# A change to a kernel

A Trainium2 kernel in Tile for eight cores. Each change is traced through the code before it is run; then its result is given, and at the end why.

## The reference

~~~python
import numpy as np
import jax
import jax.numpy as jnp
def _softmax(x, axis=-1):
    return jax.nn.softmax(x, axis=axis)
def _gelu(x):
    return jax.nn.gelu(x, approximate=True)
def _silu(x):
    return jax.nn.silu(x)
def _sigmoid(x):
    return jax.nn.sigmoid(x)
def _layernorm(x, axis=-1, eps=1e-05):
    m = jnp.mean(x, axis=axis, keepdims=True)
    v = jnp.var(x, axis=axis, keepdims=True)
    return (x - m) / jnp.sqrt(v + eps)
def _scatter_add(tgt, idx, src, axis=0):
    return tgt.at[idx].add(src)
def _segment_sum(src, seg, n):
    return jax.ops.segment_sum(src, seg, n)
kernel_name = 'mk_adj_preln_d1_adj_r2_d2340b'
def setup_float32(seed: int=0):
    np.random.seed(seed)
    _w = jnp.asarray
    def _rec_inputs():
        import jax
        import jax.numpy as jnp
        _gk = jax.random.key(0)
        x = -0.0005207 + 1.001 * jax.random.normal(jax.random.fold_in(_gk, 1), (8192, 128), jnp.float32)
        _a = jax.random.bernoulli(jax.random.fold_in(_gk, 2), 0.000244141, (8192, 8192))
        _a = jnp.logical_or(_a, jnp.swapaxes(_a, -1, -2))
        _a = jnp.logical_or(_a, jnp.eye(8192, dtype=bool))
        _af = _a.astype(jnp.float32)
        _af = _af * jax.random.uniform(jax.random.fold_in(_gk, 3), (8192, 8192), jnp.float32, 0.05, 1)
        adj = _af
        return (x, adj)
    x, adj = _rec_inputs()
    def _L0_gnn_setup():
        import jax, jax.numpy as jnp
        import numpy as np
        N = 4096
        D_IN = 128
        D_OUT = 128
        key = jax.random.key(0)
        k1, k2, k3 = jax.random.split(key, 3)
        x = jax.random.normal(k1, (N, D_IN), dtype=jnp.float32)
        adj = jax.random.uniform(k2, (N, N), dtype=jnp.float32)
        W = jax.random.normal(k3, (D_OUT, D_IN), dtype=jnp.float32) * (1.0 / np.sqrt(D_IN))
        return {'x': x, 'adj': adj, 'W': W}
    _L0_gnn_all = _L0_gnn_setup()
    _L0_gnn_in = {k: v for k, v in _L0_gnn_all.items() if k in ('W',)}
    del _L0_gnn_all
    return {'x': x, 'adj': adj, 'L0_gnn_W': _L0_gnn_in['W']}
def reference_float32(x, adj, L0_gnn_W):
    import jax
    import jax.numpy as jnp
    def _L0_gnn_ref(x, adj, W):
        import jax, jax.numpy as jnp
        import numpy as np
        N = 4096
        D_IN = 128
        D_OUT = 128
        A_hat = adj + jnp.eye(adj.shape[0], dtype=adj.dtype)
        d_inv_sqrt = jnp.sum(A_hat, axis=1) ** (-0.5)
        A_norm = d_inv_sqrt[:, None] * A_hat * d_inv_sqrt[None, :]
        support = x @ W.T
        out = A_norm @ support
        return jax.nn.relu(out)
    h = jnp.maximum(_layernorm(x, axis=-1), 0.0)
    x = x + _L0_gnn_ref(h, adj, L0_gnn_W)
    return x
_drawn_inputs = setup_float32
def setup_float32(seed=0):
    import zlib
    import numpy as np
    out = dict(_drawn_inputs(seed))
    spreads = {}
    factors = {}
    for name, (base, spread) in spreads.items():
        noise = np.random.default_rng([zlib.crc32(name.encode()), seed]).standard_normal(out[name].shape)
        drawn = base * np.exp(spread * noise) if base else spread * noise
        out[name] = jnp.asarray(drawn.astype(out[name].dtype))
    for name, factor in factors.items():
        out[name] = (out[name] * factor).astype(out[name].dtype)
    return out
def setup_inputs():
    return {k: jnp.asarray(v).astype(jnp.bfloat16) for k, v in setup_float32(0).items()}
def reference(**inputs):
    out = reference_float32(**{k: v.astype(jnp.float32) for k, v in inputs.items()})
    return jax.tree.map(lambda v: v.astype(jnp.bfloat16), out)
~~~

## The kernel

This version passes the check below.

~~~python
import concourse.bass as bass
from concourse import mybir
from concourse.libnrt import CoreAddress, get_dma_mask_from_physical, logical_to_physical_core_id
from concourse.masks import make_identity
F32 = mybir.dt.float32
BF = mybir.dt.bfloat16
U32 = mybir.dt.uint32
ACTF = mybir.ActivationFunctionType
ALU = mybir.AluOpType
ENG = mybir.EngineType
N = 8192
D = 128
R = 8
ROWS = N // R
NT = ROWS // 32
CA = [1152] * 2 + [1408] * 2 + [1536] * 14 + [1408] * 12 + [960, 704]
EARLY = 18
F = 4
PIECES = [(0, 0, 128), (1, 0, 128), (2, 0, 128), (3, 0, 64), (3, 64, 128)]
EDGES = [0, 256, 512, 768, 896, 1024]
EPS = 1e-5
UNITS = [2] * 9 + [1] * 14
BUDGET = 1550.0
SLOTS = 9
DEPTH = 6
def input_shard_spec():
    s = ("core_a", "core_b", "hbm")
    return {"x": (s, None), "adj": (s, None)}
def kernel(tc, ins, outs):
    nc = tc.nc
    x, adj, w = ins["x"], ins["adj"], ins["L0_gnn_W"]
    out = outs[0]
    ne = len(UNITS)
    starts = [sum(UNITS[:e]) for e in range(ne)]
    unit_of = [e for e in range(ne) for _ in range(UNITS[e])]
    with (
        tc.sbuf_pool(name="big", bufs=1) as big,
        tc.psum_pool(name="ps", bufs=1) as ps,
    ):
        at = big.tile([128, NT, ROWS], U32, name="at")
        h_all = big.tile([128, NT, 2, D], BF, name="h_all")
        xin = [big.tile([128, 5, 2048], BF, name="xin0"), big.tile([128, 4, 2048], BF, name="xin1")]
        gath = xin[1][:].rearrange("p t x -> p (t x)").rearrange("p (r f z) -> p r f z", r=R, f=F)
        d_sq = [big.tile([128, UNITS[e], 2], F32, name=f"d_sq{e}") for e in range(ne)]
        d_out = [big.tile([128, UNITS[e], 2], F32, name=f"d_out{e}") for e in range(ne)]
        zt = [big.tile([128, 4, D], BF, name=f"zt{k}") for k in range(4)]
        ident = big.tile([128, 128], F32, name="ident")
        identb = big.tile([128, 128], BF, name="identb")
        sel = big.tile([128, 32], BF, name="sel")
        sel2 = big.tile([128, 2, 128], BF, name="sel2")
        zero = big.tile([128, 512], BF, name="zero")
        xp = big.tile([128, 8, D], BF, name="xp")
        xn = big.tile([128, F, 2 * D], BF, name="xn")
        hs = big.tile([128, 8, D], BF, name="hs")
        st = big.tile([128, 8, 6], F32, name="st")
        mv = big.tile([128, 8, 2], F32, name="mv")
        rs = big.tile([128, 8], F32, name="rs")
        nb = big.tile([128, 8], F32, name="nb")
        wsb = big.tile([128, D], BF, name="wsb")
        wt = big.tile([128, D], BF, name="wt")
        pa = big.tile([128, NT], F32, name="pa")
        pt = big.tile([128, NT], BF, name="pt")
        pd = big.tile([128, NT], F32, name="pd")
        junk_a = big.tile([128, max(CA)], BF, name="junk_a")
        junk_d = big.tile([128, 1024], BF, name="junk_d")
        d32 = big.tile([16, 2, 32], F32, name="d32")
        tmp = big.tile([128, D], BF, name="tmp")
        xs = big.tile([128, D], BF, name="xs")
        d_nat = big.tile([128, F, 2], F32, name="d_nat")
        oT = junk_a[:, 0:ROWS]
        o_sb = gath[:, 0]
        acc = [ps.tile([128, 512], F32, name=f"acc{k}") for k in range(5)]
        y0, ca, cb = [ps.tile([128, 512], F32, name=f"y{k}") for k in range(3)]
        y = [y0, ca, cb, acc[0], acc[1], acc[2]]
        with (
            tc.collective(
                replica_groups=[list(range(R))],
                shared_outs=[h_all[:], gath],
                sems=ne + 2 * len(PIECES),
            ) as cc,
            tc.manual_schedule(),
        ):
            make_identity(nc, ident[:])
            xv = x.rearrange("(g c a e) d -> c g a (e d)", g=8, c=4, a=16)
            def load_x(c, eng):
                eng.dma_start(xp[:, 2 * c : 2 * c + 2, :].rearrange("p e d -> p (e d)"), xv[c])
            def load_half(t, h):
                nc.sync.dma_start(
                    xin[0][64 * h : 64 * h + 64, t, :],
                    adj[32 * t : 32 * t + 32, 4096 * h : 4096 * h + 4096].rearrange("b (q x) -> q b x", q=2),
                )
            load_x(0, nc.scalar)
            load_x(2, nc.scalar)
            load_half(0, 0)
            load_x(1, nc.sync)
            load_half(0, 1)
            load_x(3, nc.sync)
            load_half(1, 0)
            load_half(1, 1)
            nc.vector.memset(zero[:], 0.0)
            def slots(t, n):
                k = t % SLOTS
                return xin[0][:, k : k + n, :] if k < 5 else xin[1][:, k - 5 : k - 5 + n, :]
            def slot(t):
                return slots(t, 1)[:, 0, :]
            loads = []
            def load(t0, n):
                xt = slots(t0, n)
                for q in range(4):
                    d = nc.sync.dma_start(
                        xt[32 * q : 32 * q + 32],
                        adj[32 * t0 : 32 * t0 + 32 * n, 2048 * q : 2048 * q + 2048].rearrange(
                            "(t b) x -> b t x", b=32
                        ),
                    )
                    if len(loads) >= DEPTH:
                        tc.add_manual_dep(
                            d.ins,
                            loads[-DEPTH],
                            mybir.DependencyInfo(mybir.DependencyClass.Sync, mybir.DependencyReason.DATA),
                            reason="bounds the queue the broadcasts share",
                        )
                    loads.append(d.ins.name)
            def sums_a(t, ca):
                nc.scalar.activation(
                    out=junk_a[:, 0:ca], in_=slot(t)[:, 0:ca], func=ACTF.Copy, accum_out=pa[:, t : t + 1]
                )
            def sums_d(t, ca):
                v = slot(t)
                n = (2048 - ca) // 2
                nc.vector.scalar_tensor_tensor(
                    out=junk_d[:, 0:n],
                    in0=v[:, ca : ca + n],
                    scalar=1.0,
                    in1=v[:, ca + n : 2048],
                    op0=ALU.mult,
                    op1=ALU.add,
                    accum_out=pd[:, t : t + 1],
                )
            def flip(t):
                nc.vector.transpose(
                    out=at[:, :, 32 * t : 32 * t + 32],
                    in_=slot(t).bitcast(U32).rearrange("p (s c a) -> p c s a", s=2, a=16),
                )
            def layernorm():
                for k in range(8):
                    nc.vector.bn_stats(out=st[:, k, :], in_=xp[:, k, :])
                for k in range(8):
                    nc.vector.bn_aggr(out=mv[:, k, :], in_=st[:, k, :])
                nc.vector.tensor_scalar(
                    out=rs[:], in0=mv[:, :, 1], scalar1=EPS, scalar2=None, op0=ALU.add
                )
                nc.scalar.activation(out=rs[:], in_=rs[:], func=ACTF.Sqrt)
                nc.vector.reciprocal(out=rs[:], in_=rs[:])
                nc.vector.scalar_tensor_tensor(
                    out=nb[:], in0=mv[:, :, 0], scalar=-1.0, in1=rs[:], op0=ALU.mult, op1=ALU.mult
                )
                for k in range(4):
                    nc.scalar.activation(
                        out=hs[:, k, :], in_=xp[:, k, :], func=ACTF.Relu, scale=rs[:, k : k + 1], bias=nb[:, k : k + 1]
                    )
                for k in range(4, 8):
                    nc.gpsimd.tensor_scalar(
                        out=hs[:, k, :],
                        in0=xp[:, k, :],
                        scalar1=rs[:, k : k + 1],
                        scalar2=nb[:, k : k + 1],
                        op0=ALU.mult,
                        op1=ALU.add,
                    )
                nc.gpsimd.tensor_scalar(out=hs[:, 4:8, :], in0=hs[:, 4:8, :], scalar1=0.0, scalar2=None, op0=ALU.max)
            rowsum_ps = {}
            def rows(e):
                lo = 32 * (starts[e] // 8)
                return slice(lo, lo + 32)
            def total(e, eng):
                s = slice(starts[e], starts[e] + UNITS[e])
                eng.tensor_tensor(out=pt[:, s], in0=pa[:, s], in1=pd[:, s], op=ALU.add)
            def combine(e):
                p = (ca, cb)[e % 2][:, 0 : 2 * UNITS[e]].rearrange("p (t e) -> p t e", e=2)
                s = slice(starts[e], starts[e] + UNITS[e])
                for par in range(2):
                    nc.tensor.matmul(p[:, :, par], lhsT=sel2[:, par, :], rhs=pt[:, s], start=True, stop=True)
                rowsum_ps[e] = p
            def root(e):
                r = rows(e)
                nc.scalar.activation(out=d_sq[e][r], in_=rowsum_ps[e][r], func=ACTF.Sqrt, bias=1.0)
            def invert(e):
                r = rows(e)
                nc.vector.reciprocal(out=d_out[e][r], in_=d_sq[e][r])
            def send(e):
                s, n = starts[e], UNITS[e]
                g, k = s // 4, 2 * (s % 4)
                r = rows(e)
                z = zt[e % 4][:, 0 : 2 * n, :]
                dv = d_out[e][r].rearrange("p t e -> p (t e)").unsqueeze(2).to_broadcast([32, 2 * n, D])
                eng = nc.vector if e == ne - 1 else nc.gpsimd
                eng.tensor_tensor(out=z[r], in0=hs[r, k : k + 2 * n, :], in1=dv, op=ALU.mult)
                inc = cc.remote_dma_broadcast_einops(
                    h_all[:, s : s + n].rearrange("p t e d -> p (t e d)"),
                    z[16 * g : 16 * g + 16].rearrange("p k d -> p (k d)"),
                    remote_sem=cc.sems[e],
                    repeat="R a f -> S (R a) f",
                )
                cc.wait_inc(cc.sems[e], inc, acquire=[h_all[:, s : s + n]])
            atb = at[:].rearrange("p c i -> p (c i)").bitcast(BF).rearrange("p (c i e) -> p c e i", c=NT, e=2)
            def mm(c, par, i0, i1, stop=False):
                while i0 < i1:
                    bank = max(b for b in range(5) if EDGES[b] <= i0)
                    hi = min(i1, EDGES[bank + 1])
                    nc.tensor.matmul(
                        acc[bank][:, i0 - EDGES[bank] : hi - EDGES[bank]],
                        lhsT=h_all[:, c, par, :],
                        rhs=atb[:, c, par, i0:hi],
                        start=False,
                        stop=stop,
                        skip_group_check=True,
                    )
                    i0 = hi
            upto = [0] * ne
            def run(je, hi):
                lo = upto[je]
                if hi > lo:
                    for k in range(UNITS[je]):
                        for par in range(2):
                            mm(starts[je] + k, par, lo, hi)
                    upto[je] = hi
            def main(top, hi, budget):
                jobs = sorted(range(top + 1), key=lambda j: (j > top - 1, upto[j]))
                for je in jobs:
                    if budget <= 0:
                        break
                    cols = hi - upto[je]
                    if cols <= 0:
                        continue
                    each = max(0.53 * cols, 27.0) * 2 * UNITS[je]
                    if each > budget:
                        cols = max(64, int(cols * budget / each) // 32 * 32)
                        cols = min(cols, hi - upto[je])
                    budget -= max(0.53 * cols, 27.0) * 2 * UNITS[je]
                    run(je, upto[je] + cols)
            def fill(hi, budget=1e9, n=ne - 1):
                for je in sorted(range(n), key=lambda j: (upto[j], j)):
                    if budget <= 0:
                        break
                    budget -= max(0.53 * (hi - upto[je]), 0.0) * 2 * UNITS[je]
                    run(je, max(hi, upto[je]))
            dps = {}
            def own_sums(f, e):
                p = (cb, ca)[e % 2][0:16, 64:96]
                s = slice(16 * f, 16 * f + 16)
                nc.tensor.matmul(p, lhsT=pt[:, s], rhs=sel[:], start=True, stop=True)
                dps[f] = p
            def own_degrees(h):
                nc.scalar.activation(out=d32[:, h, :], in_=dps[h], func=ACTF.Sqrt, bias=1.0)
                nc.vector.reciprocal(out=d32[:, h, :], in_=d32[:, h, :])
            def spread(h, eng):
                for k in range(2):
                    eng.dma_start(d_nat[:, 2 * h + k, :], d32[8 * k : 8 * k + 8, h, :])
            def self_term(e):
                s = starts[e]
                for k in range(2 * UNITS[e]):
                    o = 32 * (s + k // 2) + k % 2
                    bank = max(b for b in range(5) if EDGES[b] <= o)
                    nc.tensor.matmul(
                        acc[bank][:, o - EDGES[bank] : o - EDGES[bank] + 31 : 2],
                        lhsT=zt[e % 4][:, k, :],
                        rhs=identb[:, 16 * (s // 4) : 16 * (s // 4) + 16],
                        start=False,
                        stop=False,
                        skip_group_check=True,
                    )
            nc.scalar.activation(out=rs[0:1, 0:1], in_=zero[0:1, 0:1], func=ACTF.Sqrt)
            for t in range(2, SLOTS):
                load(t, 1)
                if t == 2:
                    nc.sync.dma_start(wsb[:], w[:, :])
            nc.gpsimd.tensor_copy(identb[:], ident[:])
            nc.gpsimd.tensor_add(sel[:], ident[:, 0:32], ident[:, 32:64])
            nc.gpsimd.tensor_add(sel[:], sel[:], ident[:, 64:96])
            nc.gpsimd.tensor_add(sel[:], sel[:], ident[:, 96:128])
            for k in range(4):
                nc.gpsimd.memset(zt[k][:], 0.0)
            tp = y0[:].bitcast(BF).rearrange("p (k d) -> p k d", k=8)
            nc.tensor.transpose(tp[:, 0, :], wsb[:], identb[:])
            for k in range(5):
                nc.tensor.matmul(acc[k][:, 0:256], lhsT=zero[:, 0:128], rhs=zero[:, 0:256], start=True, stop=False, skip_group_check=True)
            layernorm()
            for par in range(2):
                nc.vector.tensor_copy(
                    sel2[:, par, :].rearrange("p (g a) -> p g a", g=8),
                    sel[:, par::2].unsqueeze(1).to_broadcast([128, 8, 16]),
                )
            nc.scalar.copy(out=wt[:], in_=tp[:, 0, :])
            pending = None
            selfs = 0
            for t in range(NT):
                e = unit_of[t]
                solo = UNITS[e] == 1
                last = t == NT - 1
                if last:
                    root(pending)
                    invert(pending)
                sums_a(t, CA[t])
                sums_d(t, CA[t])
                if t < NT - 2:
                    flip(t)
                if solo and not last:
                    total(e, nc.gpsimd)
                if pending is not None:
                    if not last:
                        root(pending)
                        invert(pending)
                    send(pending)
                    pending = None
                if t == 27:
                    own_degrees(0)
                if t + SLOTS < NT:
                    load(t + SLOTS, 1)
                if t == NT - 2:
                    nc.sync.dma_start(xn[:], x.rearrange("(f p u) d -> p f (u d)", f=F, u=2))
                    spread(0, nc.sync)
                if t == starts[e] + UNITS[e] - 1:
                    if last or not solo:
                        total(e, nc.vector)
                    combine(e)
                    if last:
                        own_sums(1, e)
                    if e == ne - 1:
                        root(e)
                        invert(e)
                        send(e)
                    else:
                        pending = e
                    if last:
                        own_degrees(1)
                        spread(1, nc.sync)
                        flip(t - 1)
                        flip(t)
                if t == 25:
                    own_sums(0, e)
                top = max([j for j in range(ne) if starts[j] + UNITS[j] - 1 <= t - (2 if t > EARLY + 2 else 3)], default=-1)
                if last:
                    fill(512, n=ne - 2)
                    fill(512)
                    for j in range(selfs, ne):
                        self_term(j)
                    fill(768, 500.0)
                else:
                    ie = e if t == starts[e] + UNITS[e] - 1 else e - 1
                    hi = min(32 * (starts[ie] + UNITS[ie]), ROWS - 64) if ie >= 0 else 0
                    main(top, hi, {NT - 4: 1300.0, NT - 3: 1800.0, NT - 2: 700.0}.get(t, BUDGET if t < 22 else 1800.0))
                    while starts[selfs] + UNITS[selfs] - 1 <= t - (2 if solo else 1):
                        self_term(selfs)
                        selfs += 1
            def pre(f):
                j = ne - 1
                for k in range(UNITS[j]):
                    for par in range(2):
                        mm(starts[j] + k, par, EDGES[f], EDGES[f + 1], stop=k == UNITS[j] - 1 and par == 1)
            def copy(f):
                (nc.vector.tensor_copy if f == 4 else nc.scalar.copy)(
                    out=oT[:, EDGES[f] : EDGES[f + 1]], in_=acc[f][:, 0 : EDGES[f + 1] - EDGES[f]]
                )
            def bank(f, u):
                return y[{(0, 1): 2, (4, 1): 5}.get((f, u), f)]
            def residual():
                nc.tensor.matmul(bank(4, 0)[:, 0:D], lhsT=identb[:], rhs=xs[:], start=True, stop=False, skip_group_check=True)
            def post(f):
                q, lo, hi = PIECES[f]
                for u in range(2):
                    nc.tensor.matmul(
                        bank(f, u)[:, D * u : D * u + D], lhsT=oT[:, 256 * q + u : 256 * q + 256 : 2], rhs=wt[:],
                        start=(u == 0 or f == 0) if f < 4 else u == 1, stop=u == 1 or f in (0, 4), skip_group_check=True,
                    )
            def finish(f):
                q, lo, hi = PIECES[f]
                split = f in (0, 4)
                for u in (1, 0) if split else (0, 1):
                    c = slice(D * u, D * u + D)
                    yu, d = bank(f, u)[lo:hi, c], d_nat[lo:hi, q, u : u + 1]
                    o, xu = o_sb[lo:hi, q, c], xn[lo:hi, q, c]
                    if split and u == 1:
                        nc.scalar.activation(out=tmp[lo:hi], in_=yu, func=ACTF.Relu, scale=d)
                    elif f == 4:
                        nc.vector.scalar_tensor_tensor(out=o, in0=yu, scalar=d, in1=xu, op0=ALU.mult, op1=ALU.max)
                    else:
                        nc.vector.scalar_tensor_tensor(out=o, in0=yu, scalar=d, in1=xu, op0=ALU.mult, op1=ALU.add)
                if f != 4:
                    c = slice(0, D if split else 2 * D)
                    nc.vector.tensor_tensor(out=o_sb[lo:hi, q, c], in0=o_sb[lo:hi, q, c], in1=xn[lo:hi, q, c], op=ALU.max)
                if split:
                    c = slice(D, 2 * D)
                    nc.vector.tensor_tensor(out=o_sb[lo:hi, q, c], in0=tmp[lo:hi], in1=xn[lo:hi, q, c], op=ALU.add)
            pre(0)
            copy(0)
            pre(1)
            copy(1)
            fill(768, 200.0)
            post(0)
            finish(0)
            fill(768, 600.0)
            post(1)
            finish(1)
            fill(768)
            pre(2)
            copy(2)
            fill(896)
            pre(3)
            copy(3)
            nc.vector.reciprocal(out=rs[:, 0:1], in_=d_nat[:, 3, 0:1])
            nc.scalar.mul(out=xs[:], in_=xn[:, 3, 0:D], mul=rs[:, 0:1])
            post(2)
            finish(2)
            fill(ROWS, 600.0)
            post(3)
            finish(3)
            fill(ROWS)
            pre(4)
            copy(4)
            residual()
            post(4)
            finish(4)
            recv = [cc.sems[ne + 2 * f : ne + 2 * f + 2] for f in range(len(PIECES))]
            sides = [(1, 4), (4, R)]
            ov = out.rearrange("(r f p u) d -> f p r (u d)", r=R, f=F, u=2)
            for arm in tc.SwitchCoreId([ENG.Pool, ENG.SP, ENG.Activation], n=128):
                rank = arm.logical % 8
                def route(src):
                    a = logical_to_physical_core_id(src, arm.node_id_4)
                    b = logical_to_physical_core_id(arm.logical - rank, arm.node_id_4)
                    to = CoreAddress.from_physical(b)
                    return to.pnc, to.rid, get_dma_mask_from_physical(a, b)
                for f, (q, p0, p1) in enumerate(PIECES):
                    if rank:
                        pnc, rid, mask = route(arm.logical)
                        cc.remote_dma(
                            gath[p0:p1, rank, q, :],
                            o_sb[p0:p1, q, :],
                            remote_sem=recv[f][rank // 4],
                            pid=pnc,
                            routing_id=rid,
                            dma_engine_mask=mask,
                        )
                    else:
                        for k, (lo, hi) in enumerate(sides):
                            inc = sum(route(arm.logical + r)[2].bit_count() for r in range(lo, hi))
                            cc.wait_inc(recv[f][k], inc, acquire=[gath[p0:p1, lo:hi, q, :]])
                if rank == 0:
                    nc.sync.dma_start(ov[0:2, :, 0, :].rearrange("f p x -> p f x"), gath[:, 0, 0:2, :])
                    for f, (q, p0, p1) in enumerate(PIECES):
                        for lo, hi in ((f < 2, 4), (4, R)):
                            eng = nc.sync
                            eng.dma_start(ov[q, p0:p1, lo:hi, :], gath[p0:p1, lo:hi, q, :])
~~~

## The check

Each version is built for the chip and then run in the instruction-level simulator with its race detector on. The run must end, and the outputs must be finite and agree with the reference within bounds. A version can fail by a data race, a semaphore race, a deadlock, NaN or inf, wrong values, a read of memory that it has not written, or a refusal by the build. The simulator fills memory that was never written with NaN and refuses most reads of bytes that still belong to an earlier tile. Tile gives a tile its slot at its first write; tiles of one tag take their slots in the order in which the code first writes them, while other ready work may be reordered; a deadlock over slots is found when the kernel is built.

## Change 1, to the kernel above

~~~diff
--- before.py
+++ after.py
@@ -17,12 +17,19 @@
 EARLY = 18
 F = 4
 PIECES = [(0, 0, 128), (1, 0, 128), (2, 0, 128), (3, 0, 64), (3, 64, 128)]
-EDGES = [0, 256, 512, 768, 896, 1024]
 EPS = 1e-5
 UNITS = [2] * 9 + [1] * 14
 BUDGET = 1550.0
 SLOTS = 9
 DEPTH = 6
+def place(t):
+    q, k = divmod(t, 8)
+    s, u = (2 * (k // 4) + k % 2, k // 2 % 2) if q == F - 1 else (k % 4, k // 4)
+    return q, s, u
+def rows_of(t):
+    q, s, u = place(t)
+    lo = 256 * q + 64 * s + u
+    return slice(lo, lo + 63, 2)
 def input_shard_spec():
     s = ("core_a", "core_b", "hbm")
     return {"x": (s, None), "adj": (s, None)}
@@ -45,12 +52,14 @@
         d_out = [big.tile([128, UNITS[e], 2], F32, name=f"d_out{e}") for e in range(ne)]
         zt = [big.tile([128, 4, D], BF, name=f"zt{k}") for k in range(4)]
         ident = big.tile([128, 128], F32, name="ident")
+        shift = big.tile([128, 8, 240], BF, name="shift")
+        sel4 = big.tile([128, 4, 128], BF, name="sel4")
         identb = big.tile([128, 128], BF, name="identb")
         sel = big.tile([128, 32], BF, name="sel")
         sel2 = big.tile([128, 2, 128], BF, name="sel2")
         zero = big.tile([128, 512], BF, name="zero")
         xp = big.tile([128, 8, D], BF, name="xp")
-        xn = big.tile([128, F, 2 * D], BF, name="xn")
+        xn = big.tile([128, 8, D], BF, name="xn")
         hs = big.tile([128, 8, D], BF, name="hs")
         st = big.tile([128, 8, 6], F32, name="st")
         mv = big.tile([128, 8, 2], F32, name="mv")
@@ -63,15 +72,14 @@
         pd = big.tile([128, NT], F32, name="pd")
         junk_a = big.tile([128, max(CA)], BF, name="junk_a")
         junk_d = big.tile([128, 1024], BF, name="junk_d")
-        d32 = big.tile([16, 2, 32], F32, name="d32")
-        tmp = big.tile([128, D], BF, name="tmp")
-        xs = big.tile([128, D], BF, name="xs")
-        d_nat = big.tile([128, F, 2], F32, name="d_nat")
-        oT = junk_a[:, 0:ROWS]
+        tmp = big.tile([128, 2, D], BF, name="tmp")
+        d_nat = big.tile([128, 8], F32, name="d_nat")
+        hT = xn[:].rearrange("p b d -> p (b d)")
+        hw = xp
         o_sb = gath[:, 0]
-        acc = [ps.tile([128, 512], F32, name=f"acc{k}") for k in range(5)]
-        y0, ca, cb = [ps.tile([128, 512], F32, name=f"y{k}") for k in range(3)]
-        y = [y0, ca, cb, acc[0], acc[1], acc[2]]
+        banks = [ps.tile([128, 512], F32, name=f"acc{k}") for k in range(6)]
+        ca, cb = [ps.tile([128, 512], F32, name=f"y{k}") for k in range(2)]
+        acc = [banks[k][:, c : c + D] for k, c in ((0, 0), (1, 0), (2, 0), (2, D), (3, 0), (3, D), (4, 0), (5, 0))]
         with (
             tc.collective(
                 replica_groups=[list(range(R))],
@@ -87,7 +95,7 @@
             def load_half(t, h):
                 nc.sync.dma_start(
                     xin[0][64 * h : 64 * h + 64, t, :],
-                    adj[32 * t : 32 * t + 32, 4096 * h : 4096 * h + 4096].rearrange("b (q x) -> q b x", q=2),
+                    adj[rows_of(t), 4096 * h : 4096 * h + 4096].rearrange("b (q x) -> q b x", q=2),
                 )
             load_x(0, nc.scalar)
             load_x(2, nc.scalar)
@@ -109,9 +117,7 @@
                 for q in range(4):
                     d = nc.sync.dma_start(
                         xt[32 * q : 32 * q + 32],
-                        adj[32 * t0 : 32 * t0 + 32 * n, 2048 * q : 2048 * q + 2048].rearrange(
-                            "(t b) x -> b t x", b=32
-                        ),
+                        adj[rows_of(t0), 2048 * q : 2048 * q + 2048].unsqueeze(1),
                     )
                     if len(loads) >= DEPTH:
                         tc.add_manual_dep(
@@ -171,7 +177,7 @@
                 nc.gpsimd.tensor_scalar(out=hs[:, 4:8, :], in0=hs[:, 4:8, :], scalar1=0.0, scalar2=None, op0=ALU.max)
             rowsum_ps = {}
             def rows(e):
-                lo = 32 * (starts[e] // 8)
+                lo = 32 * place(starts[e])[0]
                 return slice(lo, lo + 32)
             def total(e, eng):
                 s = slice(starts[e], starts[e] + UNITS[e])
@@ -190,12 +196,13 @@
                 nc.vector.reciprocal(out=d_out[e][r], in_=d_sq[e][r])
             def send(e):
                 s, n = starts[e], UNITS[e]
-                g, k = s // 4, 2 * (s % 4)
+                q, half, u = place(s)
+                g, k = 2 * q + half // 2, 4 * (half % 2) + u
                 r = rows(e)
                 z = zt[e % 4][:, 0 : 2 * n, :]
                 dv = d_out[e][r].rearrange("p t e -> p (t e)").unsqueeze(2).to_broadcast([32, 2 * n, D])
                 eng = nc.vector if e == ne - 1 else nc.gpsimd
-                eng.tensor_tensor(out=z[r], in0=hs[r, k : k + 2 * n, :], in1=dv, op=ALU.mult)
+                eng.tensor_tensor(out=z[r], in0=hw[r, k : k + 4 * n - 1 : 2, :], in1=dv, op=ALU.mult)
                 inc = cc.remote_dma_broadcast_einops(
                     h_all[:, s : s + n].rearrange("p t e d -> p (t e d)"),
                     z[16 * g : 16 * g + 16].rearrange("p k d -> p (k d)"),
@@ -204,72 +211,50 @@
                 )
                 cc.wait_inc(cc.sems[e], inc, acquire=[h_all[:, s : s + n]])
             atb = at[:].rearrange("p c i -> p (c i)").bitcast(BF).rearrange("p (c i e) -> p c e i", c=NT, e=2)
-            def mm(c, par, i0, i1, stop=False):
-                while i0 < i1:
-                    bank = max(b for b in range(5) if EDGES[b] <= i0)
-                    hi = min(i1, EDGES[bank + 1])
-                    nc.tensor.matmul(
-                        acc[bank][:, i0 - EDGES[bank] : hi - EDGES[bank]],
-                        lhsT=h_all[:, c, par, :],
-                        rhs=atb[:, c, par, i0:hi],
-                        start=False,
-                        stop=stop,
-                        skip_group_check=True,
-                    )
-                    i0 = hi
+            started = set()
+            def into(b, **kw):
+                nc.tensor.matmul(acc[b], start=b not in started, skip_group_check=True, **kw)
+                started.add(b)
+            def mm(t, b, stop=False):
+                q, half, u = place(t)
+                for j in range(2):
+                    into(
+                        b,
+                        lhsT=atb[:, 8 * q + 2 * half + j, u, 128 * b : 128 * b + 128],
+                        rhs=h_all[:, t, j, :],
+                        stop=stop and j == 1,
+                    )
             upto = [0] * ne
             def run(je, hi):
-                lo = upto[je]
-                if hi > lo:
+                for b in range(upto[je], hi):
                     for k in range(UNITS[je]):
-                        for par in range(2):
-                            mm(starts[je] + k, par, lo, hi)
-                    upto[je] = hi
-            def main(top, hi, budget):
-                jobs = sorted(range(top + 1), key=lambda j: (j > top - 1, upto[j]))
-                for je in jobs:
-                    if budget <= 0:
-                        break
-                    cols = hi - upto[je]
-                    if cols <= 0:
-                        continue
-                    each = max(0.53 * cols, 27.0) * 2 * UNITS[je]
-                    if each > budget:
-                        cols = max(64, int(cols * budget / each) // 32 * 32)
-                        cols = min(cols, hi - upto[je])
-                    budget -= max(0.53 * cols, 27.0) * 2 * UNITS[je]
-                    run(je, upto[je] + cols)
-            def fill(hi, budget=1e9, n=ne - 1):
-                for je in sorted(range(n), key=lambda j: (upto[j], j)):
-                    if budget <= 0:
-                        break
-                    budget -= max(0.53 * (hi - upto[je]), 0.0) * 2 * UNITS[je]
-                    run(je, max(hi, upto[je]))
+                        mm(starts[je] + k, b)
+                upto[je] = max(hi, upto[je])
+            def main(units, hi, budget=1e9):
+                for je in units:
+                    while upto[je] < hi and budget > 0:
+                        run(je, upto[je] + 1)
+                        budget -= 132.0 * UNITS[je]
+            def own_sums(h, e):
+                p = (cb, ca)[e % 2][:, 64:68]
+                for k in range(4):
+                    nc.tensor.matmul(
+                        p, lhsT=sel4[:, k, :], rhs=pt[:, 16 * h + k : 16 * h + 16 : 4], start=k == 0, stop=k == 3, skip_group_check=True
+                    )
+                dps[h] = p
+            def own_degrees(h):
+                nc.scalar.activation(out=d_nat[:, 4 * h : 4 * h + 4], in_=dps[h], func=ACTF.Sqrt, bias=1.0)
+                nc.vector.reciprocal(out=d_nat[:, 4 * h : 4 * h + 4], in_=d_nat[:, 4 * h : 4 * h + 4])
             dps = {}
-            def own_sums(f, e):
-                p = (cb, ca)[e % 2][0:16, 64:96]
-                s = slice(16 * f, 16 * f + 16)
-                nc.tensor.matmul(p, lhsT=pt[:, s], rhs=sel[:], start=True, stop=True)
-                dps[f] = p
-            def own_degrees(h):
-                nc.scalar.activation(out=d32[:, h, :], in_=dps[h], func=ACTF.Sqrt, bias=1.0)
-                nc.vector.reciprocal(out=d32[:, h, :], in_=d32[:, h, :])
-            def spread(h, eng):
-                for k in range(2):
-                    eng.dma_start(d_nat[:, 2 * h + k, :], d32[8 * k : 8 * k + 8, h, :])
             def self_term(e):
-                s = starts[e]
-                for k in range(2 * UNITS[e]):
-                    o = 32 * (s + k // 2) + k % 2
-                    bank = max(b for b in range(5) if EDGES[b] <= o)
-                    nc.tensor.matmul(
-                        acc[bank][:, o - EDGES[bank] : o - EDGES[bank] + 31 : 2],
-                        lhsT=zt[e % 4][:, k, :],
-                        rhs=identb[:, 16 * (s // 4) : 16 * (s // 4) + 16],
-                        start=False,
-                        stop=False,
-                        skip_group_check=True,
-                    )
+                for k in range(UNITS[e]):
+                    t = starts[e] + k
+                    q, half, u = place(t)
+                    for j in range(2):
+                        off = 112 - 32 * (t % 4) - 16 * j
+                        into(
+                            t // 4, lhsT=shift[:, 2 * q + half // 2, off : off + 128], rhs=zt[e % 4][:, 2 * k + j, :], stop=False
+                        )
             nc.scalar.activation(out=rs[0:1, 0:1], in_=zero[0:1, 0:1], func=ACTF.Sqrt)
             for t in range(2, SLOTS):
                 load(t, 1)
@@ -281,17 +266,32 @@
             nc.gpsimd.tensor_add(sel[:], sel[:], ident[:, 96:128])
             for k in range(4):
                 nc.gpsimd.memset(zt[k][:], 0.0)
-            tp = y0[:].bitcast(BF).rearrange("p (k d) -> p k d", k=8)
-            nc.tensor.transpose(tp[:, 0, :], wsb[:], identb[:])
-            for k in range(5):
-                nc.tensor.matmul(acc[k][:, 0:256], lhsT=zero[:, 0:128], rhs=zero[:, 0:256], start=True, stop=False, skip_group_check=True)
+            nc.gpsimd.memset(shift[:], 0.0)
+            nc.gpsimd.tensor_copy(shift[:, :, 112:128], identb[:].rearrange("p (g a) -> p g a", a=16))
+            nc.gpsimd.memset(sel4[:], 0.0)
+            for k in range(4):
+                nc.gpsimd.tensor_copy(sel4[:, k, 32 * k : 32 * k + 32], sel[:])
+            tw = cb[:].bitcast(BF)[:, 0:D]
+            tp = banks[4][:].bitcast(BF)
+            nc.tensor.transpose(tw, wsb[:], identb[:])
+            nc.scalar.copy(out=wt[:], in_=tw)
             layernorm()
-            for par in range(2):
+            for j in range(2):
                 nc.vector.tensor_copy(
-                    sel2[:, par, :].rearrange("p (g a) -> p g a", g=8),
-                    sel[:, par::2].unsqueeze(1).to_broadcast([128, 8, 16]),
-                )
-            nc.scalar.copy(out=wt[:], in_=tp[:, 0, :])
+                    sel2[:, j, :].rearrange("p (g a) -> p g a", g=8),
+                    sel[:, 16 * j : 16 * j + 16].unsqueeze(1).to_broadcast([128, 8, 16]),
+                )
+            def support(h):
+                for k in range(4 * h, 4 * h + 4):
+                    nc.tensor.transpose(tp[:, D * k : D * k + D], hs[:, k, :], identb[:])
+                c = slice(512 * h, 512 * h + 512)
+                nc.scalar.copy(out=hT[:, c], in_=tp[:, c])
+                for k in range(4 * h, 4 * h + 4):
+                    nc.tensor.matmul(
+                        banks[5 - 2 * h][:, D * (k % 4) : D * (k % 4) + D], lhsT=hT[:, D * k : D * k + D], rhs=wt[:],
+                        start=True, stop=True, skip_group_check=True,
+                    )
+                nc.vector.tensor_copy(hw[:, 4 * h : 4 * h + 4, :].rearrange("p k d -> p (k d)"), banks[5 - 2 * h][:])
             pending = None
             selfs = 0
             for t in range(NT):
@@ -303,7 +303,9 @@
                     invert(pending)
                 sums_a(t, CA[t])
                 sums_d(t, CA[t])
-                if t < NT - 2:
+                if t < 2:
+                    support(t)
+                if t < NT - 1:
                     flip(t)
                 if solo and not last:
                     total(e, nc.gpsimd)
@@ -318,8 +320,12 @@
                 if t + SLOTS < NT:
                     load(t + SLOTS, 1)
                 if t == NT - 2:
-                    nc.sync.dma_start(xn[:], x.rearrange("(f p u) d -> p f (u d)", f=F, u=2))
-                    spread(0, nc.sync)
+                    nc.sync.dma_start(
+                        xn[:, 0:6, :].rearrange("p (f u) d -> p f (u d)", u=2), x[0:768, :].rearrange("(f p u) d -> p f (u d)", f=3, u=2)
+                    )
+                    xl = x[768:1024, :].rearrange("(b p u) d -> u p b d", b=2, u=2)
+                    for u in range(2):
+                        nc.sync.dma_start(xn[64 * u : 64 * u + 64, 6:8, :], xl[u])
                 if t == starts[e] + UNITS[e] - 1:
                     if last or not solo:
                         total(e, nc.vector)
@@ -334,92 +340,60 @@
                         pending = e
                     if last:
                         own_degrees(1)
-                        spread(1, nc.sync)
-                        flip(t - 1)
                         flip(t)
                 if t == 25:
                     own_sums(0, e)
                 top = max([j for j in range(ne) if starts[j] + UNITS[j] - 1 <= t - (2 if t > EARLY + 2 else 3)], default=-1)
                 if last:
-                    fill(512, n=ne - 2)
-                    fill(512)
+                    main(range(ne - 2), 7)
+                    main([ne - 2], 7)
                     for j in range(selfs, ne):
                         self_term(j)
-                    fill(768, 500.0)
                 else:
-                    ie = e if t == starts[e] + UNITS[e] - 1 else e - 1
-                    hi = min(32 * (starts[ie] + UNITS[ie]), ROWS - 64) if ie >= 0 else 0
-                    main(top, hi, {NT - 4: 1300.0, NT - 3: 1800.0, NT - 2: 700.0}.get(t, BUDGET if t < 22 else 1800.0))
+                    main(
+                        sorted(range(top + 1), key=lambda j: (j > top - 1, upto[j])),
+                        min((t + 1) // 4, 7),
+                        {NT - 2: 1500.0}.get(t, BUDGET if t < 22 else 1600.0),
+                    )
                     while starts[selfs] + UNITS[selfs] - 1 <= t - (2 if solo else 1):
                         self_term(selfs)
                         selfs += 1
-            def pre(f):
-                j = ne - 1
-                for k in range(UNITS[j]):
-                    for par in range(2):
-                        mm(starts[j] + k, par, EDGES[f], EDGES[f + 1], stop=k == UNITS[j] - 1 and par == 1)
-            def copy(f):
-                (nc.vector.tensor_copy if f == 4 else nc.scalar.copy)(
-                    out=oT[:, EDGES[f] : EDGES[f + 1]], in_=acc[f][:, 0 : EDGES[f + 1] - EDGES[f]]
-                )
-            def bank(f, u):
-                return y[{(0, 1): 2, (4, 1): 5}.get((f, u), f)]
-            def residual():
-                nc.tensor.matmul(bank(4, 0)[:, 0:D], lhsT=identb[:], rhs=xs[:], start=True, stop=False, skip_group_check=True)
-            def post(f):
-                q, lo, hi = PIECES[f]
-                for u in range(2):
-                    nc.tensor.matmul(
-                        bank(f, u)[:, D * u : D * u + D], lhsT=oT[:, 256 * q + u : 256 * q + 256 : 2], rhs=wt[:],
-                        start=(u == 0 or f == 0) if f < 4 else u == 1, stop=u == 1 or f in (0, 4), skip_group_check=True,
-                    )
+            def pre(b):
+                mm(NT - 1, b, stop=True)
             def finish(f):
                 q, lo, hi = PIECES[f]
-                split = f in (0, 4)
-                for u in (1, 0) if split else (0, 1):
-                    c = slice(D * u, D * u + D)
-                    yu, d = bank(f, u)[lo:hi, c], d_nat[lo:hi, q, u : u + 1]
-                    o, xu = o_sb[lo:hi, q, c], xn[lo:hi, q, c]
-                    if split and u == 1:
-                        nc.scalar.activation(out=tmp[lo:hi], in_=yu, func=ACTF.Relu, scale=d)
-                    elif f == 4:
-                        nc.vector.scalar_tensor_tensor(out=o, in0=yu, scalar=d, in1=xu, op0=ALU.mult, op1=ALU.max)
-                    else:
-                        nc.vector.scalar_tensor_tensor(out=o, in0=yu, scalar=d, in1=xu, op0=ALU.mult, op1=ALU.add)
-                if f != 4:
-                    c = slice(0, D if split else 2 * D)
-                    nc.vector.tensor_tensor(out=o_sb[lo:hi, q, c], in0=o_sb[lo:hi, q, c], in1=xn[lo:hi, q, c], op=ALU.max)
-                if split:
-                    c = slice(D, 2 * D)
-                    nc.vector.tensor_tensor(out=o_sb[lo:hi, q, c], in0=tmp[lo:hi], in1=xn[lo:hi, q, c], op=ALU.add)
-            pre(0)
-            copy(0)
-            pre(1)
-            copy(1)
-            fill(768, 200.0)
-            post(0)
-            finish(0)
-            fill(768, 600.0)
-            post(1)
-            finish(1)
-            fill(768)
-            pre(2)
-            copy(2)
-            fill(896)
-            pre(3)
-            copy(3)
-            nc.vector.reciprocal(out=rs[:, 0:1], in_=d_nat[:, 3, 0:1])
-            nc.scalar.mul(out=xs[:], in_=xn[:, 3, 0:D], mul=rs[:, 0:1])
-            post(2)
-            finish(2)
-            fill(ROWS, 600.0)
-            post(3)
+                if f >= 3:
+                    b = 3 + f
+                    t0 = tmp[:, f - 3, :]
+                    nc.vector.scalar_tensor_tensor(
+                        out=t0, in0=acc[b], scalar=d_nat[:, b : b + 1], in1=xn[:, b, :], op0=ALU.mult, op1=ALU.add
+                    )
+                    for u in range(2):
+                        i = slice(64 * u, 64 * u + 64)
+                        nc.vector.tensor_tensor(
+                            out=o_sb[lo:hi, q, D * u : D * u + D], in0=t0[i], in1=xn[i, b, :], op=ALU.max
+                        )
+                    return
+                o, xq = o_sb[:, q, :], xn[:, 2 * q : 2 * q + 2, :].rearrange("p u d -> p (u d)")
+                if f == 0:
+                    nc.scalar.activation(out=tmp[:, 0, :], in_=acc[1], func=ACTF.Relu, scale=d_nat[:, 1:2])
+                for u in range(1 + (f > 0)):
+                    b = 2 * q + u
+                    nc.vector.scalar_tensor_tensor(
+                        out=o[:, D * u : D * u + D], in0=acc[b], scalar=d_nat[:, b : b + 1], in1=xn[:, b, :], op0=ALU.mult, op1=ALU.add
+                    )
+                c = slice(0, D if f == 0 else 2 * D)
+                nc.vector.tensor_tensor(out=o[:, c], in0=o[:, c], in1=xq[:, c], op=ALU.max)
+                if f == 0:
+                    nc.vector.tensor_tensor(out=o[:, D : 2 * D], in0=tmp[:, 0, :], in1=xq[:, D : 2 * D], op=ALU.add)
+            for f in range(3):
+                pre(2 * f)
+                pre(2 * f + 1)
+                finish(f)
+            pre(6)
             finish(3)
-            fill(ROWS)
-            pre(4)
-            copy(4)
-            residual()
-            post(4)
+            main(range(ne - 1), 8)
+            pre(7)
             finish(4)
             recv = [cc.sems[ne + 2 * f : ne + 2 * f + 2] for f in range(len(PIECES))]
             sides = [(1, 4), (4, R)]
~~~

### Trace

1. Hunks in order.
- `EDGES` goes. `place` and `rows_of` permute which adjacency rows form tile t.
- New tiles `shift` [128,8,240] and `sel4`. `xn` becomes [128,8,D], `d_nat` [128,8], `tmp` [128,2,D]. `d32` and `xs` go. `hT` aliases `xn`, and `hw` aliases `xp`.
- PSUM becomes six `banks` plus `ca`, `cb`. The eight `acc` blocks of 128 columns sit at (0,0) (1,0) (2,0) (2,D) (3,0) (3,D) (4,0) (5,0).
- `load_half` and `load` use `rows_of`. `rows` and `send` use `place`.
- `mm` makes adjacency stationary and h moving. `into` picks `start` from the set `started`. `main` is reworked and `fill` goes. `own_sums`, `own_degrees` and `self_term` are rewritten, and `spread` goes.
- The zeroing matmuls go. `shift`, `sel4`, `sel2` and `support` are built.
- The loop calls `support(t)` for t<2 and flips up to t=30, with 31 in the last block. The `xn` loads change.
- The tail becomes `pre`/`finish` without `copy`, `post` or `residual`.

2. Row mapping. For q<3, tile t covers local rows 256q+64s+u+2b. t=5 gives q=0, s=1, u=1, block 1, partitions 32..63, so partition p is row 2p+1. For q=3, t=26 gives k=2, s=0, u=1, block 6, partitions 64..95, rows 769+2b. `xl` puts row 768+128b+2p+u at partition 64u+p, block 6+b. These agree, and so does `finish` for f>=3, which moves `t0[64u:64u+64]` to `lo:hi`.

3. Does `send` pick the rows the peers contract? `flip` puts node 1024r+32c+2a+e at partition (r,a), chunk c, parity e. `mm` uses c=8q+2·half+j and parity u, hence local row 256q+64·half+32j+2a+u. `xp` holds row 128g+32c'+2a+e at free index 2c'+e. g=2q+half//2 and k=4(half%2)+u with step 2 give the same row. Two-tile units stop at 1+8-1=8, and solo units at 5+3=8, both inside 8.

4. Degrees. `sel2[:, j]` selects b=16j+a, matching z's (t, j) order. `own_sums` sums `sel4[:,k]` over `pt[:, 16h+k::4]`, so output (32k+b, m) is block 4h+m. Its four matmuls are consecutive with start only at k=0. At t=25, e=16 puts them in `cb` while `combine` used `ca`. At t=31, e=22 gives `cb` again. The later `combine` start in `cb` clears bits only, and `dps` data stays readable.

5. `support`. Transposes of `hs` land in `banks[4]` as bf16, 8·128·2=2048 bytes, exactly the bank. hT is copied per half, and products fill `banks[5]`, then `banks[3]`. `hw` is written in iterations 0 and 1, and `send(0)` comes at t=2, so every byte has a writer. `wt` is copied before `layernorm`. `layernorm` has read `xp` before `hw` overwrites it, and `xn` is reloaded at t=30 after hT's reads, which are tracked.

6. `self_term`. The offset is 112-32(t%4)-16j, from 112 down to 0, and 112+128=240 fits. Nonzero columns land at 32(t%4)+16j+a, from partitions of group g only. Stale `zt` rows meet zeros and are finite. Reuse by `send(e+4)` comes later than `self_term(e)`.

7. Space. Large tiles: 131072+16384+20480+16384=184320. Then `shift` 3840, `sel4` 1024, ident 512, identb 256, sel 64, sel2 512, zero 1024, xp, xn and hs 6144, zt 4096, st/mv/rs/nb 320, wsb and wt 512, pa/pt/pd 320, junk 5120, tmp 512, d_nat 32, and 46 degree tiles at 32 bytes 1472. The sum is 210080 against about 212,800, so about 2,700 bytes remain. PSUM is 6+2=8 banks.

8. Are adjacency columns flipped before use? At t, `hi=(t+1)//4` needs tiles up to 4hi-1≤t, flipped in the same iteration or before. Block 7 is used only after the last `flip(31)`. This holds.

9. Now the start flags. `nc.tensor.matmul(acc[b], start=b not in started, ...)` keys the flag by block, while blocks 2 and 3 share `banks[2]` and blocks 4 and 5 share `banks[3]`. The Trainium skill's PSUM page states that a `first_mm` matmul clears the written bits of the whole 2 KiB bank in the quadrants it touches, and that the other group's next matmul without it overwrites its partial sum with no error. The question is whether block 2 is complete before block 3 starts.

10. By hand. At t=10 unit 4 (tiles 8, 9) satisfies 9<=9, so `self_term(4)` calls `into(2, ...)` with start=True. At t=11, `hi=3` and units 0..3 begin to run block 2. At t=14 unit 6 (tiles 12, 13) satisfies 13<=13, and `self_term(6)` calls `into(3, ...)` with start=True over all 128 output partitions. Every written bit of `banks[2]` clears, block 2's columns 0..127 included. No unit beyond `top` has touched block 2 by then: at t=14, top is 4 (11<=11 adds unit 5, so top=5). Units 6..22 still owe block 2 a contribution.

11. The next block 2 matmul has start=False. Its bits are clear, so it replaces the sum held there: self terms of tiles 8..11 and whatever earlier units added. Later ones accumulate on the remainder. PE runs in program order, so this happens on every schedule. The same occurs in `banks[3]`: block 4 starts with `self_term(8)` at t=18, and block 5 starts with a tile-20 self term at t=22 (20<=20), while units 9 onward still feed block 4.

12. Could the simulator clear only the written columns? The old `post(3)` wrote `acc[0][:, 128:256]` with start=False over an old sum, after u=0 started on columns 0:128 alone. That version gave right values, so the clear is bank-wide there too. `skip_group_check=True` silences any group check on the new calls.

13. Effect on output. Block 2 is rows 256+2p and block 4 is rows 512+2p on each core. They lose at least their own diagonal term, which carries (adj_ii+1) partly through the self term. A row here has only a handful of nonzeros, so the relu part changes visibly. Values stay finite.

14. The tail. `finish` uses legal operands: one PSUM tensor input at most, and SBUF pairs with equal start partitions. `o_sb` lies in slots whose last readers were flips of tiles 23..26, long past. No unordered access appears in the printed lines.

15. Weighing. Mapping, space and initialisation hold. The bank-wide clear between blocks 2/3 and 4/5 is certain on every schedule and raises no error, so finite wrong values are the forecast. The narrow SBUF margin is the only lesser doubt.

Verdict before the run: it gives wrong values (chance of passing: 4 in 100).

### Result

The version gave wrong values.

~~~text
AssertionError: relative error 1.367923e-01 > 2e-2
assert 0.1367922697040934 < 0.02
~~~

## Trying a fix

Steps 9 to 11 found the fault behind the relative error 1.367923e-01 > 2e-2: `started` is keyed by block, not bank. Blocks 2/3 and 4/5 are both cured in `into`: only the first matmul in each of the six banks may start.

~~~diff
--- before.py
+++ after.py
@@ -214,6 +214,7 @@
             started = set()
             def into(b, **kw):
-                nc.tensor.matmul(acc[b], start=b not in started, skip_group_check=True, **kw)
-                started.add(b)
+                k = (0, 1, 2, 2, 3, 3, 4, 5)[b]
+                nc.tensor.matmul(acc[b], start=k not in started, skip_group_check=True, **kw)
+                started.add(k)
             def mm(t, b, stop=False):
                 q, half, u = place(t)
~~~

Block 3's first matmul now finds its column bits clear from block 2's start and overwrites; block 5 does likewise after block 4's start. The baseline's `post(1)` and `post(2)` already passed with an unstarted second half of a bank, on columns never written before. No tile or instruction is added. The remaining risk is a second value error hidden under the first; the row mapping and degrees check out by hand. Chance of passing: 91 in 100.

The patched version passed the check.

The run confirms the patch (not run on a chip). It cures the fault: one start per bank inside `into` keeps both sums, and the shared banks and the rest of the change stay. No overlap is given up. One forecast clause is false: "on columns never written before" holds for `post(1)`, but `post(0)` had already written columns 128 to 255 of `cb`, which `post(2)` then uses.

## Why change 1 failed

The rule comes from the Trainium skill's PSUM page: on trn2 a start clears the written bits of its whole bank in the quadrants it writes, whatever columns it fills. In the kernel before the change, one zeroing matmul per `acc` bank held the only start during accumulation, and every `mm` used `start=False`.

By the same page, a chip loses the sums too, with no error raised (not run).

The trace in hindsight. Steps 9 to 11 decided it, with the right cause.

- **Step 10:** "at t=14, top is 4" is false. Its own parenthesis corrects it: `top` is 5, so unit 5 runs block 2 before `self_term(6)`.
- **Step 11:** "block 4 starts with `self_term(8)` at t=18" is false. Tile 18 is solo, so 17<=16 fails. Block 4 starts at t=19, in `main`, with unit 0, before `self_term(8)`.
- **Step 11:** "units 9 onward still feed block 4" is false. By the budgets, units 9, 10 and 11 had reached `upto` 5 before t=22's self term, so units 12 onward follow.
- **Step 14:** "flips of tiles 23..26" is false for `o_sb`. It is the first half of slot 5, whose last tile is 23.

The SBUF sum of 210080 recounts. The numerical failure shows that the build accepted the space, settling the margin doubt.

To carry over. When accumulators on disjoint columns are repacked so that two share a PSUM bank and a quadrant, check whether a start of one group falls between two matmuls of the other. Where it does, one cure is to let only the first matmul issued in that bank and quadrant start.
